# A change to a kernel

A Trainium2 kernel in raw Bass. Each change is traced through the code before it is run; then its result is given, and at the end why.

## The inputs

The reference program's inputs, by name, type and shape:

~~~text
x: float32 [4, 512, 128]
cond_1024: float32 [4, 128]
ctx_1024: float32 [4, 77, 128]
mask_BxS2_bf1: bool [4, 77]
mask_SxS_bk0: bool [512, 512]
L0_xcond_adaLN_W: float32 [128, 1152]
L0_xcond_adaLN_b: float32 [1152]
L0_xcond_norm1_w: float32 [128]
L0_xcond_qkv_W: float32 [128, 384]
L0_xcond_attn_out_W: float32 [128, 128]
L0_xcond_normc_w: float32 [128]
L0_xcond_cq_W: float32 [128, 128]
L0_xcond_ck_W: float32 [128, 128]
L0_xcond_cv_W: float32 [128, 128]
L0_xcond_co_W: float32 [128, 128]
L0_xcond_norm2_w: float32 [128]
L0_xcond_mlp_W1: float32 [128, 512]
L0_xcond_mlp_b1: float32 [512]
L0_xcond_mlp_W2: float32 [512, 128]
L0_xcond_mlp_b2: float32 [128]
L1_xcond_w_ada: float32 [128, 1152]
L1_xcond_b_ada: float32 [1152]
L1_xcond_w_qkv: float32 [128, 384]
L1_xcond_b_qkv: float32 [384]
L1_xcond_w_so: float32 [128, 128]
L1_xcond_b_so: float32 [128]
L1_xcond_w_q: float32 [128, 128]
L1_xcond_b_q: float32 [128]
L1_xcond_w_kv: float32 [128, 256]
L1_xcond_b_kv: float32 [256]
L1_xcond_w_co: float32 [128, 128]
L1_xcond_b_co: float32 [128]
L1_xcond_w_m1: float32 [128, 1024]
L1_xcond_b_m1: float32 [1024]
L1_xcond_w_m2: float32 [512, 128]
L1_xcond_b_m2: float32 [128]
L2_xcond_Wq: float32 [128, 128]
L2_xcond_bq: float32 [128]
L2_xcond_Wkv: float32 [128, 256]
L2_xcond_bkv: float32 [256]
L2_xcond_Wp: float32 [128, 128]
L2_xcond_bp: float32 [128]
L2_xcond_Wss_q: float32 [128, 256]
L2_xcond_bss_q: float32 [256]
L2_xcond_Wss_kv: float32 [128, 256]
L2_xcond_bss_kv: float32 [256]
L3_xcond_ada_w: float32 [128, 768]
L3_xcond_ada_b: float32 [768]
L3_xcond_qkv_w: float32 [128, 384]
L3_xcond_qkv_b: float32 [384]
L3_xcond_self_o_w: float32 [128, 128]
L3_xcond_self_o_b: float32 [128]
L3_xcond_norm2_g: float32 [128]
L3_xcond_norm2_b: float32 [128]
L3_xcond_q_w: float32 [128, 128]
L3_xcond_q_b: float32 [128]
L3_xcond_kv_w: float32 [128, 256]
L3_xcond_kv_b: float32 [256]
L3_xcond_cross_o_w: float32 [128, 128]
L3_xcond_cross_o_b: float32 [128]
L3_xcond_mlp_w1: float32 [128, 512]
L3_xcond_mlp_b1: float32 [512]
L3_xcond_mlp_w2: float32 [512, 128]
L3_xcond_mlp_b2: float32 [128]
~~~

## The kernel

This version passes the check below. Parts that the changes do not touch are left out, as marked.

~~~python
import numpy as np
import concourse.bass as bass
from concourse import mybir
from contextlib import ExitStack
f32, bf16, u8 = mybir.dt.float32, mybir.dt.bfloat16, mybir.dt.uint8
ALU, ACT, AX = mybir.AluOpType, mybir.ActivationFunctionType, mybir.AxisListType
B, L, C, H, D, LC = 4, 512, 128, 16, 8, 77
PT = 128
NT = L // PT
G = 4
ITEMS = B * (H // G)
COMBOS = 6
KR = D * COMBOS
MASK0 = KR + 3
SCALE = float(np.float32(1.0) / np.sqrt(np.float32(D)))
NEG = -float(2 ** 100)
LOW = -3.0e38
SHIFT = 32
WIN = 64
ADA = [("L0_xcond_adaLN_W", 9), ("L1_xcond_w_ada", 9), ("L2_xcond_Wss_q", 2), ("L2_xcond_Wss_kv", 2),
       ("L3_xcond_ada_w", 6)]
WTS = [("L0_xcond_qkv_W", 3), ("L0_xcond_attn_out_W", 1), ("L0_xcond_cq_W", 1), ("L0_xcond_ck_W", 1),
# ... lines 23 to 28 left out
VECS = [("L0_xcond_adaLN_b", 9), ("L0_xcond_norm1_w", 1), ("L0_xcond_normc_w", 1), ("L0_xcond_norm2_w", 1),
# ... lines 30 to 34 left out
GATES = [("L0_xcond_adaLN_b", 2), ("L0_xcond_adaLN_b", 5), ("L0_xcond_adaLN_b", 8), ("L1_xcond_b_ada", 2),
         ("L1_xcond_b_ada", 5), ("L1_xcond_b_ada", 8), ("L3_xcond_ada_b", 2), ("L3_xcond_ada_b", 5)]
ROWS = [("L0_xcond_mlp_b2", 0), ("L1_xcond_b_qkv", 2), ("L1_xcond_b_so", 0), ("L1_xcond_b_kv", 1),
# ... lines 38 to 40 left out
def starts(table):
    at, n = {}, 0
    for name, k in table:
        at[name] = n
        n += k
    return at, n
ADA_AT, N_ADA = starts(ADA)
WTS_AT, N_WTS = starts(WTS)
VEC_AT, N_VEC = starts(VECS)
N_W0 = WTS_AT["L1_xcond_w_qkv"]
PHASES = [
# ... lines 52 to 67 left out
EPS = [1e-5, 1e-5, 1e-5, 1e-6, 1e-6, 1e-6, 1e-5, 1e-6, 1e-6, 1e-6]
LN_KV = 10
SELF, WINDOW, CROSS = "self", "window", "cross"
ATTS = [dict(kind=SELF, mask=True), dict(kind=CROSS, kc=0, mask=True), dict(kind=WINDOW),
        dict(kind=CROSS, kc=1, topk=True), dict(kind=CROSS, kc=2), dict(kind=SELF), dict(kind=CROSS, kc=3)]
CONTEXT = [("L0_xcond_ck_W", 0, "L0_xcond_cv_W", 0, None, None),
# ... lines 74 to 76 left out
BIAS = 64
for a in ATTS:
    a["KT"] = NT if a["kind"] == SELF else 1
    a["KP"] = LC if a["kind"] == CROSS else PT
    a["CM"] = NT * G if a["kind"] == SELF else 4
    a["LA"] = 2 if a["kind"] == SELF else 3
chunks = units = loads = 0
for k, a in enumerate(ATTS):
    a["k"], a["item0"], a["m0"], a["u0"] = k, BIAS + ITEMS * k, BIAS + chunks, BIAS + units
    a["t0"] = BIAS + 2 * units
    a["selfs"] = sum(x["kind"] == SELF for x in ATTS[:k])
    own = 16 if a["kind"] == CROSS and a.get("mask") else 0
# ... lines 89 to 91 left out
    a["mask_rows"] = {0: 32, 2: 48, 3: 64}.get(k, 0)
    chunks += ITEMS * a["CM"]
    units += ITEMS * a["KT"]
def with_(key):
    return [p for p, ph in enumerate(PHASES) if ph.get(key)]
STEP = {"ln": list(range(len(PHASES))), "post": with_("post"), "q": with_("proj"), "kv": with_("kv"),
        "mlp": with_("mlp")}
def nth(step, p, s):
    return B * STEP[step].index(p) + s + 1
def mlp_chunks(p):
    return 2 * NT if PHASES[p]["mlp"][5] else NT
def nth_chunk(p, s, c):
    return sum(B * mlp_chunks(x) for x in STEP["mlp"] if x < p) + s * mlp_chunks(p) + c + 1
def parts_written(p, s):
    return sum(16 * (6 if PHASES[x].get("kv") else 3) for x in STEP["q"] if x <= p)
def build(nc, x, ctx_in, mask_kv, mask_ss, ada, wts, vecs, gate_rows, bias_rows, rope, ident_in, side_in, out):
    stack = ExitStack()
    with stack:
        def sb(name, shape, dt=f32):
            return stack.enter_context(nc.sbuf_tensor(name, shape, dt))
        def sem(name):
            return stack.enter_context(nc.semaphore(name))
        q_scr = nc.dram_tensor("q_scr", (B, C, COMBOS, L), bf16, kind="Internal").ap()
        k_scr = nc.dram_tensor("k_scr", (B, C, COMBOS, L), bf16, kind="Internal").ap()
        c_scr = nc.dram_tensor("c_scr", (len(CONTEXT), B, C, COMBOS, LC), bf16, kind="Internal").ap()
        q_rows = q_scr.rearrange("b (g h d) s t -> (b g) (d s) h t", g=G, h=G)
        k_rows = k_scr.rearrange("b (g h d) s t -> (b g) (d s) h t", g=G, h=G)
        c_rows = [c_scr[l].rearrange("b (g h d) s t -> (b g) (d s) h t", g=G, h=G) for l in range(len(CONTEXT))]
        X = sb("X", [PT, B, NT, C])
        W = sb("W", [C, N_WTS, C])
        COL = sb("COL", [C, N_VEC])
        BROW = sb("BROW", [1, len(ROWS), C])
        ONES = sb("ONES", [1, PT])
        GATE = sb("GATE", [PT, len(GATES), B, C])
        SCSH = sb("SCSH", [C, 2, 11, B])
        IDF = sb("IDF", [PT, PT])
        IDB = sb("IDB", [PT, PT], bf16)
        IDNEG = sb("IDNEG", [PT, PT], bf16)
        SIDE = sb("SIDE", [4, L], bf16)
        SELM = sb("SELM", [PT, G, PT], bf16)
        MROW = sb("MROW", [2, B, LC], bf16)
        WROT = sb("WROT", [C, 2, C])
        QS = sb("QS", [PT, 4, G, L], bf16)
        KS = sb("KS", [PT, 4, G, L], bf16)
        ZERO = sb("ZERO", [3, L], bf16)
        P = sb("P", [PT, 2, G, L])
        UT = P
        V = sb("V", [PT, B, NT, H, D + 1])
        VC = sb("VC", [LC, len(CONTEXT), B, H, D + 1])
        VG = sb("VG", [PT, 4, NT, G, 32])
        OTS = sb("OTS", [PT, 2, L])
        ON = sb("ON", [PT, B, NT, C])
        SHARE = sb("SHARE", [PT, 6144], bf16)
        COS = SHARE[:, 0:1024].bitcast(f32)
        SIN = SHARE[:, 1024:2048].bitcast(f32)
        MASKN = SHARE[:, 2048:4096].rearrange("p (t k) -> p t k", t=NT)
        MASKT = SHARE[:, 4096:6144].rearrange("p (t k) -> p t k", t=NT)
        REST = SHARE[:, 0:4 * NT * G * LC].rearrange("p (u t h k) -> p u t h k", u=4, t=NT, h=G)
        XN = sb("XN", [PT, 2, NT, C])
        HT = sb("HT", [C, 2, L + SHIFT])
        OT_ = sb("OT_", [C, 2, L])
        TMP = sb("TMP", [PT, NT, C])
        RA = sb("RA", [C, 2, L])
        PARTS = sb("PARTS", [C, 2, 2, 3, L], bf16)
        V8 = sb("V8", [PT, 4, NT, G, 8])
        V8B = sb("V8B", [PT, G, 8])
        TK = sb("TK", [PT, NT, G, LC])
        JUNK = sb("JUNK", [PT, 2, L], bf16)
        MRES = sb("MRES", [PT, 2, NT, G])
        MP = sb("MP", [PT, 4, NT, G, 3], bf16)
        MTS = sb("MTS", [PT, 4, L], bf16)
        RC = sb("RC", [PT, 2, NT, G])
        STAT = sb("STAT", [PT, NT, 6])
        MV = sb("MV", [PT, NT, 2])
        VE = sb("VE", [PT, NT])
        RSTD = sb("RSTD", [PT, 2, NT])
        HALF = sb("HALF", [PT, NT])
        COND = sb("COND", [C, 3, B])
        PF = P[:, :, :, :].rearrange("p a b c -> p (a b c)")
        ADAW = PF[:, 0:N_WTS * 0 + 28 * C].rearrange("p (n c) -> p n c", c=C)
        CTX = OTS[0:LC, 0, :].rearrange("p (b c) -> p b c", b=B)
        CTN = OTS[0:LC, 1, :].rearrange("p (b c) -> p b c", b=B)
        CXT = RA[:, 0, 0:B * LC]
        CZT = RA[:, 1, 0:B * LC]
        CREST = TMP[:, :, :].rearrange("p a b -> p (a b)")[:, 0:B * LC]
        CREP = ON[:, 0:2, :, :]
        VROW = XN[:, 0, 0, :]
        GROW = XN[0:1, 1, :, :].rearrange("p a b -> p (a b)")
        MSKU = ON[:, 2, :, :].rearrange("p a b -> p (a b)").bitcast(u8).rearrange("p (t k) -> p t k", t=NT)
        MKU = ON[0:2, 3, 0, :].bitcast(u8)[:, 0:B * LC]
        GROWS = HT[0:1, :, :].rearrange("p a b -> p (a b)")[:, 0:len(GATES) * C].rearrange("p (n c) -> p n c", c=C)
        bank = [stack.enter_context(nc.psum_tensor(f"bank{i}", [PT, 512], f32)) for i in range(2)]
        ST = [stack.enter_context(nc.psum_tensor(f"scoresT{i}", [PT, 2, 512], f32)) for i in range(2)]
        b6 = stack.enter_context(nc.psum_tensor("bank6", [PT, 512], f32))
        b7 = stack.enter_context(nc.psum_tensor("bank7", [PT, 512], f32))
        bk = [bank[0][:, :], bank[1][:, :], ST[0][:, 0, :], ST[0][:, 1, :], ST[1][:, 0, :], ST[1][:, 1, :],
              b6[:, :], b7[:, :]]
        ld_vec, ld_id, ld_ada, ld_grow, ld_brow, ld_w0, ld_w1, ld_rope, ld_mask, ld_ctx, ld_side = (
            sem(f"ld_{n}") for n in ("vec", "id", "ada", "grow", "brow", "w0", "w1", "rope", "mask", "ctx", "side"))
        ld_x = [sem(f"ld_x{s}") for s in range(B)]
        consts, set_pe, set_act, set_dve, set_pool = (
            sem(n) for n in ("consts", "set_pe", "set_act", "set_dve", "set_pool"))
        ctx_k_dma = [sem(f"ctx_k_dma{l}") for l in range(len(CONTEXT))]
        dve_step, pool_step = sem("dve_step"), sem("pool_step")
        on_turned, ot_ready, out_done, post_added = (sem(n) for n in ("on_turned", "ot_ready", "out_done", "post_added"))
        stats_ready, rstd_ready, xn_ready, xn_turned, h_ready = (
            sem(n) for n in ("stats_ready", "rstd_ready", "xn_ready", "xn_turned", "h_ready"))
        proj_q, proj_k, proj_v, v_ready = (sem(n) for n in ("proj_q", "proj_k", "proj_v", "v_ready"))
        q_roped = sem("q_roped")
        part1 = [sem("q_part1"), sem("k_part1")]
        rest1 = [sem("q_rest1"), sem("k_rest1")]
        part2 = [sem("q_part2"), sem("k_part2")]
        part3 = [sem("q_part3"), sem("k_part3")]
        scratch_written = [sem(f"scratch_written{s}") for s in range(B)]
        up_done, act_done, glu_done, down_done, mlp_added = (
            sem(n) for n in ("up_done", "act_done", "glu_done", "down_done", "mlp_added"))
        stored = sem("stored")
        m_scored, m_reduced, max_split, max_turned, max_copied = (
            sem(n) for n in ("m_scored", "m_reduced", "max_split", "max_turned", "max_copied"))
        t_scored, exp_done, vg_ready, pv_done, ot_copied, o_turned, o_inverted, o_normed = (
            sem(n) for n in ("t_scored", "exp_done", "vg_ready", "pv_done", "ot_copied", "o_turned", "o_inverted",
                             "o_normed"))
        loaded = [sem(f"loaded{u}") for u in range(4)]
        mask_rows = sem("mask_rows")
        max_rows = [sem(f"max_rows{u}") for u in range(4)]
        top_read, rest_marked = sem("top_read"), sem("rest_marked")
        pool_gate, dve_gate = sem("pool_gate"), sem("dve_gate")
        def wt(name, chunk=0):
            return W[:, WTS_AT[name] + chunk, :]
        def col(name, chunk=0):
            i = VEC_AT[name] + chunk
            return COL[:, i:i + 1]
        def brow(name, chunk=0):
            return BROW[0:1, ROWS.index((name, chunk)), :]
        def w_ready(eng, name):
            eng.wait_ge(ld_w0 if WTS_AT[name] < N_W0 else ld_w1, 16)
        def items(eng, body):
            with eng.Fori(0, B - 1) as it:
                for u in range(G):
                    body(it, u, False)
            for u in range(G):
                body(B - 1, u, True)
        def att_over(eng, k, *sems):
            a = ATTS[k]
            for s in sems:
                if s is exp_done:
                    eng.wait_ge(exp_done, a["t0"] + 2 * ITEMS * a["KT"])
                elif s is o_normed:
                    eng.wait_ge(o_normed, a["item0"] + ITEMS)
                elif s is m_reduced:
                    eng.wait_ge(m_reduced, a["m0"] + ITEMS * a["CM"])
                elif s is pv_done:
                    eng.wait_ge(pv_done, a["u0"] + ITEMS * a["KT"])
                elif s is o_turned:
                    eng.wait_ge(o_turned, a["item0"] + ITEMS)
        def h_last_read(eng, p, s):
            if "mlp" in PHASES[p]:
                eng.wait_ge(up_done, nth_chunk(p, s, mlp_chunks(p) - 1))
            elif PHASES[p].get("kv"):
                eng.wait_ge(proj_v, nth("kv", p, s))
            else:
                eng.wait_ge(proj_q, nth("q", p, s))
        def att_of(p):
            return PHASES[p - 1].get("att") if p else None
        block = stack.enter_context(nc.Block())
        @block.sync
        def _(sp):
            sp.dma_start(VROW[0:N_VEC, :], vecs).then_inc(ld_vec, 16)
            sp.dma_start(IDF[:, :], ident_in).then_inc(ld_id, 16)
            sp.dma_start(X[:, 0, :, :], x[0].rearrange("(t p) c -> p t c", p=PT)).then_inc(ld_x[0], 16)
            sp.dma_start(ADAW, ada).then_inc(ld_ada, 16)
            sp.dma_start(GROWS, gate_rows).then_inc(ld_grow, 16)
            sp.dma_start(W[:, 0:N_W0, :], wts[:, 0:N_W0, :]).then_inc(ld_w0, 16)
            sp.dma_start(CTX, ctx_in.rearrange("b k c -> k b c")).then_inc(ld_ctx, 16)
            sp.dma_start(BROW[0:1, :, :], bias_rows).then_inc(ld_brow, 16)
            for s in range(1, B):
                sp.dma_start(X[:, s, :, :], x[s].rearrange("(t p) c -> p t c", p=PT)).then_inc(ld_x[s], 16)
            sp.dma_start(SHARE[:, 0:2048].bitcast(f32), rope).then_inc(ld_rope, 16)
            sp.dma_start(MSKU, mask_ss.rearrange("(t p) k -> p t k", p=PT)).then_inc(ld_mask, 16)
            sp.dma_start(MKU, mask_kv.rearrange("b k -> (b k)")[None, :].broadcast_to([2, B * LC])
                         ).then_inc(ld_mask, 16)
            sp.dma_start(TMP[0:4, :, :].rearrange("p a b -> p (a b)"), side_in).then_inc(ld_side, 16)
            sp.dma_start(W[:, N_W0:N_WTS, :], wts[:, N_W0:N_WTS, :]).then_inc(ld_w1, 16)
            RUNS = {0: [(0, 3, None), (3, 2, None), (5, 1, None)],
                    1: [(0, 3, 0), (3, 2, 1), (5, 1, 2)]}
            def write_parts(dst, parts, side, done):
                for first, n, one in RUNS[side]:
                    src = parts[:, 0:n] if one is None else parts[:, one:one + 1].broadcast_to(
                        [C, n] + list(parts.shape[2:]))
                    sp.dma_start(dst[:, first:first + n], src).then_inc(done, 16)
            def context_parts(l):
                sp.wait_ge(set_dve, CTX_K_DVE[l])
                sp_parts = PARTS[:, 0, l % 2, :, 0:B * LC].rearrange("c s (b k) -> c s b k", b=B)
                for first, n, one in RUNS[1]:
                    for b in range(B):
                        sp.dma_start(c_scr[l, b, :, first:first + n, :],
                                     sp_parts[:, one:one + 1, b, :].broadcast_to([C, n, LC])
                                     ).then_inc(ctx_k_dma[l], 16)
            for l in range(len(CONTEXT)):
                context_parts(l)
            def phase(p):
                ph = PHASES[p]
                for s in range(B):
                    if not ph.get("proj"):
                        continue
                    for side in range(2 if ph.get("kv") else 1):
                        sp.wait_ge(part3[side], nth("kv" if side else "q", p, s))
                        write_parts((k_scr if side else q_scr)[s], PARTS[:, s % 2, side], side, scratch_written[s])
            def load(a, it, u, zero):
                item = bass.ds(it * G + u, 1)
                keys = L if a["kind"] != CROSS else LC
                rows = k_rows if a["kind"] != CROSS else c_rows[a["kc"]]
                sp.dma_start(QS[0:KR, u, :, :], q_rows[item].rearrange("o r h t -> r (o h) t")).then_inc(loaded[u], 16)
                sp.dma_start(KS[0:KR, u, :, 0:keys],
                             rows[item].rearrange("o r h t -> r (o h) t")).then_inc(loaded[u], 16)
                if a["kind"] == CROSS and a.get("mask"):
                    sp.dma_start(KS[MASK0:MASK0 + 2, u, :, 0:LC],
                                 MROW[:, bass.ds(it, 1), :].broadcast_to([2, G, LC])).then_inc(loaded[u], 16)
                if zero:
                    sp.dma_start(QS[KR:KR + 3, u, :, :], ZERO[:, None, :].broadcast_to([3, G, L])).then_inc(loaded[u], 16)
            def attention(a, p):
# ... lines 313 to 330 left out
                def max_to_q(it, u):
                    it, u = (it, u) if u < G else (it + 1, u - G)
                    sp.wait_ge(max_copied, it * G + (a["item0"] + u + 1))
                    for h in range(G):
                        sp.dma_start(QS[KR:KR + 3, u, h, :], MTS[3 * h:3 * h + 3, u, :]).then_inc(max_rows[u], 16)
                def step(it, u, last):
                    if a["kind"] == SELF and not (last and u == G - 1):
                        max_to_q(it, u + 1)
                    if not last:
                        sp.wait_ge(t_scored, it * (2 * G * a["KT"]) + (a["t0"] + 2 * a["KT"] * (u + 1)))
                        load(a, it + 1, u, a["kind"] == SELF)
# ... lines 342 to 354 left out
        def _(pe):
# ... lines 356 to 398 left out
            for l, (kw, kc, vw, vc, kb, vb) in enumerate(CONTEXT):
# ... lines 400 to 405 left out
                for b in range(B):
                    o = bk[5][0:LC, b * C:b * C + C]
                    if vb:
                        pe.matmul(o, ONES[0:1, 0:LC], brow(vb, 1), start=True, stop=False)
                    mm = pe.matmul(o, src[:, b * LC:b * LC + LC], wt(vw, vc), start=not vb, stop=True)
                mm.then_inc(set_pe, 1)
            pe.wait_ge(set_dve, CTX_K_DVE[-1])
            pe.wait_ge(set_act, CTX_V_ACT[-1])
            pe.wait_ge(consts, N_CONSTS)
            def entry(p):
                k = att_of(p)
                if k is not None:
                    att_over(pe, k, m_reduced, exp_done, o_normed)
                elif p:
                    pe.wait_ge(mlp_added, nth("mlp", p - 1, B - 1))
            def post(p, s):
# ... lines 422 to 431 left out
                for t in range(NT):
                    o = bk[1][:, t * C:t * C + C]
                    if bias:
                        pe.matmul(o, ONES[0:1, 0:PT], brow(bias), start=True, stop=False)
                    mm = pe.matmul(o, OT_[:, s % 2, t * PT:t * PT + PT], wt(name), start=not bias, stop=True)
                mm.then_inc(out_done, 1)
            def turn_xn(p, s):
                pe.wait_ge(xn_ready, nth("ln", p, s))
                if s >= 1:
                    pe.wait_ge(h_ready, nth("ln", p, s - 1))
                for t in range(NT):
                    mm = pe.transpose(bk[2][:, t * PT:t * PT + PT], XN[:, s % 2, t, :], IDF[:, :])
                mm.then_inc(xn_turned, 1)
                pe.wait_ge(h_ready, nth("ln", p, s))
            def project(p, s):
# ... lines 447 to 457 left out
                mm.then_inc(proj_q, 1)
                if not ph.get("kv"):
                    return
                if s >= 1:
# ... lines 462 to 468 left out
                for t in range(NT):
                    o = bk[7][:, t * C:t * C + C]
                    if bias:
                        pe.matmul(o, ONES[0:1, 0:PT], brow(bias, 2), start=True, stop=False)
                    mm = pe.matmul(o, h[:, t * PT:t * PT + PT], wt(name, 2), start=not bias, stop=True)
                mm.then_inc(proj_v, 1)
            def mlp(p, s):
# ... lines 476 to 500 left out
            def phase(p):
                entry(p)
                for s in range(B + 1):
                    if s < B and "post" in PHASES[p]:
                        post(p, s)
                    if s >= 1:
                        turn_xn(p, s - 1)
                        (mlp if "mlp" in PHASES[p] else project)(p, s - 1)
            def attention(a, p):
                KT, KP, CM, LA, kind = a["KT"], a["KP"], a["CM"], a["LA"], a["kind"]
                masked, topk = a.get("mask"), a.get("topk")
                pe.wait_ge(part3[0], nth("q", p, B - 1))
# ... lines 513 to 520 left out
                def m_scores(it, u, c):
# ... lines 522 to 524 left out
                    if topk:
                        pe.wait_ge(top_read, it * (G * CM) + (BIAS + CM * u + c - 1))
                    else:
                        pe.wait_ge(m_reduced, it * (G * CM) + (a["m0"] + CM * u + c - 1))
                    o = bank[c % 2]
                    if kind == SELF:
# ... lines 531 to 543 left out
                def turn_max(it, u):
                    it, u = (it, u) if u < G else (it + 1, u - G)
                    pe.wait_ge(max_split, it * G + (a["item0"] + u + 1))
                    for qt in range(NT):
                        mm = pe.transpose(b7[:, :].bitcast(bf16)[0:3 * G, qt * PT:qt * PT + PT],
                                          MP[:, u, qt, :, :].rearrange("p h s -> p (h s)"), IDB[:, :])
                    mm.then_inc(max_turned, 1)
                def t_scores(it, u, kt, pr):
# ... lines 552 to 558 left out
                    for x in range(2):
                        h = 2 * pr + x
                        o = ST[pr][0:KP, x, :]
                        if kind == SELF:
                            mm = pe.matmul(o, KS[:, u, h, kt * PT:kt * PT + PT], QS[:, u, h, :],
                                           start=True, stop=not masked)
                            if masked:
                                mm = pe.matmul(o, IDB[:, :], MASKT[:, kt, :], start=False, stop=True)
                            continue
                        pe.matmul(o, SELM[:, h, 0:KP], MTS[:, u, :], start=True, stop=False)
                        if kind == WINDOW:
# ... lines 570 to 573 left out
                            continue
                        mm = pe.matmul(o, KS[:, u, h, 0:LC], QS[:, u, h, :], start=False, stop=not topk)
                        if topk:
                            for qt in range(NT):
# ... lines 578 to 594 left out
                def turn_out(it, u, prior):
                    back = 1 if prior else 0
                    pe.wait_ge(ot_copied, it * G + (a["item0"] + u + 1 - back))
                    for qt in range(NT):
                        mm = pe.transpose(b7[:, qt * PT:qt * PT + PT], OTS[:, (u - back) % 2, qt * PT:qt * PT + PT],
                                          IDF[:, :])
                    mm.then_inc(o_turned, 1)
                def b7_free(it, u, maxes, outs):
                    pe.wait_ge(max_copied, it * G + (a["item0"] + u + maxes))
                    pe.wait_ge(o_normed, it * G + (a["item0"] + u + outs))
                def item(it, u, last, first=False):
                    left = G - u if last else 2 * G
                    per = CM // KT
                    for kt in range(KT):
                        def m(c):
                            if left > LA:
                                m_scores(it, u + LA, kt * per + c)
                        def t(pr):
                            if kt + 1 < KT:
                                t_scores(it, u, kt + 1, pr)
                            elif left > 1:
                                t_scores(it, u + 1, 0, pr)
# ... lines 617 to 625 left out
                        m(3)
                        if kt == 0 and not first:
                            b7_free(it, u, LA if left > LA - 1 else left, -1)
                            turn_out(it, u, True)
                for u in range(LA):
                    for c in range(CM):
                        m_scores(0, u, c)
                for u in range(LA - 1):
# ... lines 634 to 641 left out
            def with_first(eng, a, item):
                for u in range(G):
                    item(0, u, False, first=(u == 0))
                with eng.Fori(1, B - 1) as it:
                    for u in range(G):
                        item(it, u, False)
                for u in range(G):
                    item(B - 1, u, True)
# ... lines 650 to 654 left out
        def _(act):
            ACT_ID, ACT_EXP = ACT.Identity, ACT.Exp
            for s in (exp_done, ot_copied, max_copied):
                act.sem_inc(s, BIAS)
            act.preload_act_table(ACT_EXP)
            act.wait_ge(set_pe, 1)
# ... lines 661 to 692 left out
            def post(p, s):
                act.wait_ge(on_turned, nth("post", p, s))
                if s >= 2:
                    act.wait_ge(out_done, nth("post", p, s - 2))
                if PHASES[p - 1].get("roll"):
                    act.activation(OT_[:, s % 2, SHIFT:L], bk[0][:, 0:L - SHIFT], ACT.Copy)
                    act.activation(OT_[:, s % 2, 0:SHIFT], bk[0][:, L - SHIFT:L], ACT.Copy).then_inc(ot_ready, 1)
                else:
                    act.activation(OT_[:, s % 2, :], bk[0], ACT.Copy).then_inc(ot_ready, 1)
            def scaled(p, s):
                ln = PHASES[p]["ln"]
                sc, sh = SCSH[:, 0, ln, s:s + 1], SCSH[:, 1, ln, s:s + 1]
                act.wait_ge(xn_turned, nth("ln", p, s))
                if p or s >= 2:
                    h_last_read(act, *((p, s - 2) if s >= 2 else (p - 1, s + 2)))
                if PHASES[p].get("roll"):
                    act.activation(HT[:, s % 2, L:L + SHIFT], bk[2][:, 0:SHIFT], ACT_ID, scale=sc, bias=sh)
                act.activation(HT[:, s % 2, 0:L], bk[2], ACT_ID, scale=sc, bias=sh).then_inc(h_ready, 1)
# ... lines 711 to 736 left out
            def mlp(p, s):
                w1, b1, _, _, _, glu = PHASES[p]["mlp"]
                for j in range(NT):
                    act.wait_ge(up_done, nth_chunk(p, s, 2 * j if glu else j))
                    if s >= 2:
                        act.wait_ge(down_done, nth("mlp", p, s - 2))
                    i = 2 * j if glu else j
                    act.activation(UT[:, s % 2, j, :], bk[3 + i % 4], ACT.Silu if glu else ACT.Gelu_apprx_tanh,
                                   bias=col(b1, j)).then_inc(act_done, 1)
            def phase(p):
                for s in range(B + 1):
                    if s < B and "post" in PHASES[p]:
                        post(p, s)
                    if s >= 1:
                        scaled(p, s - 1)
                        (mlp if "mlp" in PHASES[p] else first_parts)(p, s - 1)
            def attention(a, p):
                KT, KP, LA, kind = a["KT"], a["KP"], a["LA"], a["kind"]
                act.preload_act_table(ACT_EXP)
                def exps(it, u, kt):
                    n = KT * u + kt
                    for pr in range(2):
                        act.wait_ge(t_scored, it * (2 * G * KT) + (a["t0"] + 2 * n + pr + 1))
                        act.wait_ge(pv_done, it * (G * KT) + (a["u0"] + n - 1))
                        act.activation(P[0:KP, n % 2, 2 * pr:2 * pr + 2, :], ST[pr][0:KP, :, :], ACT_EXP, scale=SCALE
                                       ).then_inc(exp_done, 1)
                def copy_max(it, u):
                    it, u = (it, u) if u < G else (it + 1, u - G)
                    act.wait_ge(max_turned, it * G + (a["item0"] + u + 1))
                    act.wait_ge(t_scored, it * (2 * G * KT) + (a["t0"] + 2 * KT * (u - 3)))
                    act.activation(MTS[0:3 * G, u, :], b7[:, :].bitcast(bf16)[0:3 * G, 0:L], ACT.Copy
                                   ).then_inc(max_copied, 1)
                def copy_out(it, u):
                    act.wait_ge(pv_done, it * (G * KT) + (a["u0"] + KT * (u + 1)))
                    act.wait_ge(o_turned, it * G + (a["item0"] + u - 1))
                    act.activation(OTS[:, u % 2, :], b6[:, :], ACT.Copy).then_inc(ot_copied, 1)
                def item(it, u, last, first=False):
                    left = G - u if last else 2 * G
                    for kt in range(KT):
                        exps(it, u, kt)
                        if kt == 0:
                            if not first:
                                copy_out(it, u - 1)
                            if left > LA - 1:
                                copy_max(it, u + LA - 1)
                for u in range(LA - 1):
                    copy_max(0, u)
                for u in range(G):
                    item(0, u, False, first=(u == 0))
                with act.Fori(1, B - 1) as it:
                    for u in range(G):
                        item(it, u, False)
                for u in range(G):
                    item(B - 1, u, True)
                copy_out(B - 1, G - 1)
            for p in range(len(PHASES)):
                phase(p)
                if "att" in PHASES[p]:
                    attention(ATTS[PHASES[p]["att"]], p)
        @block.vector
        def _(dve):
            steps = [0]
            def link(i):
                steps[0] += 1
                i.then_inc(dve_step, 1)
                dve.wait_ge(dve_step, steps[0])
            for s in (m_reduced, o_inverted, o_normed, top_read):
                dve.sem_inc(s, BIAS)
            cond = COL[:, VEC_AT["cond_1024"]:VEC_AT["cond_1024"] + B]
            dve.wait_ge(ld_id, 16)
            dve.tensor_copy(IDB[:, :], IDF[:, :])
            dve.tensor_scalar(IDNEG[:, :], IDF[:, :], NEG, None, ALU.mult)
            for tile in (QS[32:64, :, :, :], QS[64:PT, :, :, :], KS[64:PT, :, :, :]):
                dve.memset(tile.rearrange("p a b c -> p (a b c)").bitcast(f32), 0.0)
            dve.memset(VG[:, :, :, :, :], 0.0)
            dve.wait_ge(set_act, 2)
            dve.tensor_copy(COND[:, 0, :], cond)
            link(dve.tensor_scalar(COND[:, 1, :], COND[:, 1, :], 1.0, None, ALU.add))
            link(dve.reciprocal(COND[:, 1, :], COND[:, 1, :]))
            dve.tensor_tensor(COND[:, 2, :], cond, COND[:, 1, :], ALU.mult).then_inc(set_dve, 1)
            dve.wait_ge(set_dve, DVE_COND)
            dve.tensor_copy(CREP[:, 0, :, :], COND[:, 0, :][:, :, None].broadcast_to([C, B, C]))
            dve.tensor_copy(CREP[:, 1, :, :], COND[:, 2, :][:, :, None].broadcast_to([C, B, C])
                            ).then_inc(set_dve, 1)
            dve.wait_ge(ld_mask, 32)
            dve.tensor_scalar(MROW[:, :, :].rearrange("p b k -> p (b k)"), MKU, -NEG, NEG, ALU.mult,
                              ALU.add)
            dve.tensor_scalar(MASKN, MSKU, -NEG, NEG, ALU.mult, ALU.add).then_inc(set_dve, 1)
            dve.wait_ge(set_pe, 2)
            mod = bk[1].rearrange("p (n b) -> p n b", b=B)
            def put(kind, ln, ada_name, chunk, bias_name, plus=0.0):
                return dve.tensor_scalar(SCSH[:, kind, ln, :], mod[:, ADA_AT[ada_name] + chunk, :],
                                         col(bias_name, chunk), plus, ALU.add, ALU.add)
            for j, w in enumerate(("L0_xcond_norm1_w", "L0_xcond_normc_w", "L0_xcond_norm2_w")):
                put(1, j, "L0_xcond_adaLN_W", 3 * j, "L0_xcond_adaLN_b")
                link(put(0, j, "L0_xcond_adaLN_W", 3 * j + 1, "L0_xcond_adaLN_b", 1.0))
                dve.tensor_scalar(SCSH[:, 0, j, :], SCSH[:, 0, j, :], col(w), None, ALU.mult)
                put(1, 3 + j, "L1_xcond_w_ada", 3 * j, "L1_xcond_b_ada")
                put(0, 3 + j, "L1_xcond_w_ada", 3 * j + 1, "L1_xcond_b_ada", 1.0)
            for ln, ada_name, bias_name in ((6, "L2_xcond_Wss_q", "L2_xcond_bss_q"),
                                            (LN_KV, "L2_xcond_Wss_kv", "L2_xcond_bss_kv")):
                put(0, ln, ada_name, 0, bias_name, 1.0)
                put(1, ln, ada_name, 1, bias_name)
            for ln, chunk in ((7, 0), (9, 3)):
                put(1, ln, "L3_xcond_ada_w", chunk, "L3_xcond_ada_b")
                put(0, ln, "L3_xcond_ada_w", chunk + 1, "L3_xcond_ada_b", 1.0)
            dve.tensor_copy(SCSH[:, 0, 8, :], col("L3_xcond_norm2_g").broadcast_to([C, B]))
            dve.tensor_copy(SCSH[:, 1, 8, :], col("L3_xcond_norm2_b").broadcast_to([C, B])
                            ).then_inc(set_dve, 1)
            dve.wait_ge(ld_w0, 16)
            for i in range(2):
                w = wt("L0_xcond_qkv_W", i).rearrange("p (h d) -> p h d", d=D)
                r = WROT[:, i, :].rearrange("p (h d) -> p h d", d=D)
                dve.tensor_scalar(r[:, :, 0:D // 2], w[:, :, D // 2:D], -1.0, None, ALU.mult)
                last = dve.tensor_copy(r[:, :, D // 2:D], w[:, :, 0:D // 2])
            last.then_inc(set_dve, 1)
            dve.wait_ge(ld_ctx, 16)
            for b in range(B):
                i = dve.bn_stats(STAT[0:LC, b, :], CTX[:, b, :])
            link(i)
            for b in range(B):
                i = dve.bn_aggr(MV[0:LC, b, :], STAT[0:LC, b, :])
            i.then_inc(set_dve, 1)
# ... lines 860 to 881 left out
            def post(p, s):
                gate = PHASES[p]["post"][2]
                dve.wait_ge(out_done, nth("post", p, s))
                ps = bk[1].rearrange("p (t c) -> p t c", t=NT)
                if gate is None:
                    dve.tensor_tensor(X[:, s, :, :], ps, X[:, s, :, :], ALU.add).then_inc(post_added, 1)
                else:
                    link(dve.tensor_tensor(TMP[:, :, :], ps,
                                           GATE[:, gate, s, :][:, None, :].broadcast_to([PT, NT, C]), ALU.mult))
                    dve.tensor_tensor(X[:, s, :, :], TMP[:, :, :], X[:, s, :, :], ALU.add).then_inc(post_added, 1)
                dve.wait_ge(post_added, nth("post", p, s))
            def stats(p, s):
                if p == 0:
                    dve.wait_ge(ld_x[s], 16)
                if p or s:
                    dve.wait_ge(xn_ready, nth("ln", p, s) - 1)
                    dve.wait_ge(rstd_ready, nth("ln", p, s) - 1)
                for t in range(NT):
                    i = dve.bn_stats(STAT[:, t, :], X[:, s, t, :])
                link(i)
                for t in range(NT):
                    i = dve.bn_aggr(MV[:, t, :], STAT[:, t, :])
                i.then_inc(stats_ready, 1)
            def normalise(p, s):
                dve.wait_ge(rstd_ready, nth("ln", p, s))
                if p or s >= 2:
                    dve.wait_ge(xn_turned, nth("ln", p, s) - 2)
                dve.wait_ge(stats_ready, nth("ln", p, s))
                for t in range(NT):
                    i = dve.tensor_scalar(XN[:, s % 2, t, :], X[:, s, t, :], MV[:, t, 0:1], RSTD[:, s % 2, t:t + 1],
                                          ALU.subtract, ALU.mult)
                i.then_inc(xn_ready, 1)
# ... lines 914 to 945 left out
            def mlp(p, s):
                w1, b1, _, _, gate, glu = PHASES[p]["mlp"]
                if glu:
                    for j in range(NT):
                        dve.wait_ge(act_done, ACT_FROM[p] + NT * s + j + 1)
                        dve.wait_ge(up_done, nth_chunk(p, s, 2 * j + 1))
                        dve.scalar_tensor_tensor(out=UT[:, s % 2, j, :], in0=bk[3 + (2 * j + 1) % 4],
                                                 scalar=col(b1, NT + j), in1=UT[:, s % 2, j, :], op0=ALU.add,
                                                 op1=ALU.mult).then_inc(glu_done, 1)
                dve.wait_ge(down_done, nth("mlp", p, s))
                ps = bk[7].rearrange("p (t c) -> p t c", t=NT)
                link(dve.tensor_tensor(TMP[:, :, :], ps, GATE[:, gate, s, :][:, None, :].broadcast_to([PT, NT, C]),
                                       ALU.mult))
                dve.tensor_tensor(X[:, s, :, :], TMP[:, :, :], X[:, s, :, :], ALU.add).then_inc(mlp_added, 1)
                dve.wait_ge(mlp_added, nth("mlp", p, s))
            def phase(p):
                for s in range(B + 1):
                    if s < B:
                        if "post" in PHASES[p]:
                            post(p, s)
                        stats(p, s)
                        normalise(p, s)
                    if s >= 1:
                        (mlp if "mlp" in PHASES[p] else rests)(p, s - 1)
            def attention(a, p):
                KT, CM, kind = a["KT"], a["CM"], a["kind"]
                def reduce(it, u, c, first=False):
                    it, u = (it, u) if u < G else (it + 1, u - G)
                    if c == 0:
                        dve.wait_ge(max_split, it * G + (a["item0"] + u - 3))
                    if a.get("topk"):
                        top16(it, u, c, first)
                        return
                    dve.wait_ge(m_scored, it * (G * CM) + (a["m0"] + CM * u + c + 1))
                    ps = bank[c % 2]
                    if kind == SELF:
                        h, qt = c // NT, c % NT
                        o = V8[:, u, qt, h, 0:1]
                        if a.get("mask"):
                            dve.wait_ge(m_reduced, it * (G * CM) + (a["m0"] + CM * u + c - 1))
                            dve.sem_inc(dve_gate, 1)
                            i = dve.tensor_tensor_reduce(JUNK[:, c % 2, :], ps[:, :], MASKN[:, qt, :], 1.0, LOW,
                                                         ALU.add, ALU.max, o)
                        else:
                            i = dve.tensor_reduce(o, ps[:, :], AX.X, ALU.max)
                    elif kind == WINDOW:
                        i = dve.tensor_reduce(V8[:, u, :, c, 0], ps[:, :].rearrange("p (t k) -> p t k", t=NT), AX.X,
                                              ALU.max)
                    else:
                        i = dve.tensor_reduce(V8[:, u, c, :, 0], ps[:, :].rearrange("p (h k) -> p h k", h=G)[:, :, 0:LC],
                                              AX.X, ALU.max)
                    i.then_inc(m_reduced, 1)
                def top16(it, u, c, first):
                    ps = bank[c % 2][:, :].rearrange("p (h k) -> p h k", h=G)
                    dve.wait_ge(m_scored, it * (G * CM) + (a["m0"] + CM * u + c + 1))
                    dve.sem_inc(dve_gate, 1)
                    dve.wait_ge(rest_marked, it * (G * CM) + (BIAS + CM * u + c - 3))
                    dve.sem_inc(dve_gate, 1)
                    for h in range(G):
                        dve.max(V8[:, u, c, h, :], ps[:, h, 0:LC])
                    if not first:
                        for h in range(G):
                            dve.max(V8B[:, h, :], TK[:, (c - 1) % NT, h, :])
                    dve.drain()
                    for h in range(G):
                        i = dve.match_replace(TK[:, c, h, :], V8[:, u, c, h, :], ps[:, h, 0:LC], LOW)
                    i.then_inc(top_read, 1)
                    if not first:
                        for h in range(G):
                            i = dve.match_replace(TK[:, (c - 1) % NT, h, :], V8B[:, h, :], TK[:, (c - 1) % NT, h, :],
                                                  LOW)
                        i.then_inc(m_reduced, 1)
                    dve.drain()
                def top16_end():
                    for h in range(G):
                        dve.max(V8B[:, h, :], TK[:, NT - 1, h, :])
                    dve.drain()
                    for h in range(G):
                        i = dve.match_replace(TK[:, NT - 1, h, :], V8B[:, h, :], TK[:, NT - 1, h, :], LOW)
                    i.then_inc(m_reduced, 1)
                def norm(it, u):
                    dve.wait_ge(o_turned, it * G + (a["item0"] + u + 1))
                    ps = b7[:, :].rearrange("p (t h d) -> p t h d", t=NT, h=G)
                    dve.reciprocal(RC[:, u % 2, :, :], ps[:, :, :, D]).then_inc(o_inverted, 1)
                    dve.wait_ge(o_inverted, it * G + (a["item0"] + u + 1))
                    b, g = (it, u) if u >= 0 else (it - 1, G - 1)
                    o = ON[:, bass.ds(b, 1), :, g * G * D:(g + 1) * G * D].rearrange(
                        "p o t (h d) -> p (o t) h d", d=D)
                    dve.tensor_tensor(o, ps[:, :, :, 0:D],
                                      RC[:, u % 2, :, :][:, :, :, None].broadcast_to([PT, NT, G, D]), ALU.mult
                                      ).then_inc(o_normed, 1)
                def item(it, u, last, first=False):
                    left = G - u if last else 2 * G
                    for kt in range(KT):
                        if left > a["LA"]:
                            for c in range(kt * CM // KT, (kt + 1) * CM // KT):
                                reduce(it, u + a["LA"], c)
                            if a.get("topk") and last:
                                top16_end()
                        if kt == 0 and not first:
                            norm(it, u - 1)
                for u in range(a["LA"]):
                    for c in range(CM):
                        reduce(0, u, c, first=(u == c == 0))
                for u in range(G):
                    item(0, u, False, first=(u == 0))
                with dve.Fori(1, B - 1) as it:
                    for u in range(G):
                        item(it, u, False)
                for u in range(G):
                    item(B - 1, u, True)
                norm(B - 1, G - 1)
            for p in range(len(PHASES)):
                phase(p)
                if "att" in PHASES[p]:
                    attention(ATTS[PHASES[p]["att"]], p)
        @block.gpsimd
        def _(pool):
            def fill(tile, value):
                pool.memset(tile, value).then_inc(consts, 1)
                pool.drain()
            fill(ONES[:, :], 1.0)
            fill(HALF[:, :], -0.5)
            fill(ZERO[:, :], 0.0)
            fill(MTS[:, :, :], 1.0)
            fill(V[:, :, :, :, :], 1.0)
            fill(VC[:, :, :, :, :], 1.0)
            fill(KS[32:64, :, :, :], -1.0)
            pool.memset(SELM[:, :, :], 0.0).then_inc(pool_step, 1)
            pool.wait_ge(pool_step, 1)
            for s in range(3):
                i = pool.affine_select(out=SELM[:, :, :], in_=SELM[:, :, :], compare_op=ALU.not_equal, fill=-1.0,
                                       base=-s, pattern=[[-3, G], [0, PT]], channel_multiplier=1).then_inc(pool_step, 1)
                pool.wait_ge(pool_step, 2 + s)
            pool.drain().then_inc(consts, 1)
            for s in (vg_ready, max_split, rest_marked):
                pool.sem_inc(s, BIAS)
            steps = [4]
            def link(i):
                steps[0] += 1
                i.then_inc(pool_step, 1)
                pool.wait_ge(pool_step, steps[0])
            def rsqrt(var, dst, tmp, half, eps):
                link(pool.tensor_scalar(tmp, var, eps, None, ALU.add))
                return pool.tensor_tensor(dst, tmp, half, ALU.pow)
# ... lines 1091 to 1094 left out
            def phase(p):
                for s in range(B):
                    pool.wait_ge(stats_ready, nth("ln", p, s))
                    if p or s >= 2:
                        pool.wait_ge(xn_ready, nth("ln", p, s) - 2)
                    if p or s:
                        pool.wait_ge(rstd_ready, nth("ln", p, s) - 1)
                    rsqrt(MV[:, :, 1], RSTD[:, s % 2, :], VE[:, :], HALF[:, :], EPS[p]).then_inc(rstd_ready, 1)
            def attention(a, p):
                KT, KP, CM, kind = a["KT"], a["KP"], a["CM"], a["kind"]
                if PHASES[p].get("kv"):
                    pool.wait_ge(v_ready, nth("kv", p, B - 1))
                else:
                    pool.wait_ge(set_act, CTX_V_ACT[a["kc"]])
                    pool.wait_ge(pv_done, a["u0"])
                    pool.drain()
                    pool.memset(VG[64:PT, :, :, :, :], 0.0)
                    pool.drain()
                def step(it, u, last):
                    pool.wait_ge(pv_done, it * (G * KT) + (a["u0"] + KT * (u - 3)))
                    pool.sem_inc(pool_gate, 1)
                    b = bass.ds(it, 1)
                    if kind == CROSS:
# ... lines 1118 to 1124 left out
                    if a.get("topk"):
                        pool.wait_ge(t_scored, it * (2 * G * KT) + (a["t0"] + 2 * KT * (u - 3)))
                        pool.sem_inc(pool_gate, 1)
                        for c in range(CM):
                            pool.wait_ge(m_reduced, it * (G * CM) + (a["m0"] + CM * u + c + 1))
                            pool.sem_inc(pool_gate, 1)
                            pool.tensor_scalar(REST[:, u, c, :, :], TK[:, c, :, :], LOW, None, ALU.is_gt
                                               ).then_inc(rest_marked, 1)
                    pool.wait_ge(m_reduced, it * (G * CM) + (a["m0"] + CM * (u + 1)))
                    pool.sem_inc(pool_gate, 1)
                    pool.wait_ge(max_turned, it * G + (a["item0"] + u - 3))
                    pool.sem_inc(pool_gate, 1)
                    mx = V8[:, u, :, :, 0]
                    pool.tensor_copy(MP[:, u, :, :, 0], mx)
                    pool.drain()
                    pool.tensor_tensor(MRES[:, 0, :, :], mx, MP[:, u, :, :, 0], ALU.subtract)
                    pool.drain()
                    pool.tensor_copy(MP[:, u, :, :, 1], MRES[:, 0, :, :])
                    pool.drain()
                    pool.tensor_tensor(MP[:, u, :, :, 2], MRES[:, 0, :, :], MP[:, u, :, :, 1], ALU.subtract
                                       ).then_inc(max_split, 1)
# ... lines 1146 to 1148 left out
            for s in (m_scored, max_turned, t_scored, pv_done, o_turned):
                pool.sem_inc(s, BIAS)
            for p in range(len(PHASES)):
                phase(p)
                if "att" in PHASES[p]:
                    attention(ATTS[PHASES[p]["att"]], p)
DVE_COND, DVE_REP, DVE_MASK, DVE_SCSH, DVE_ROT, DVE_CSTAT, DVE_CTXN, DVE_SIDE = range(1, 9)
CTX_K_DVE = [DVE_SIDE + 2 * (l + 1) for l in range(len(CONTEXT))]
ACT_GATE = 2
ACT_MASK = ACT_GATE + len(GATES)
ACT_CTX = ACT_MASK + NT
CTX_ACT = ACT_CTX + 2
CTX_V_ACT = [CTX_ACT + 3 * l + 2 for l in range(len(CONTEXT))]
CTX_PE = 2 + len(GATES) + NT + 2
N_CONSTS = 8
ACT_FROM = {p: sum(B * NT for x in STEP["mlp"] if x < p) for p in STEP["mlp"]}
def prior_write(p, s):
    if s >= 2:
        return s - 2, parts_written(p, s - 2)
    i = STEP["q"].index(p)
    return (s + 2, parts_written(STEP["q"][i - 1], s + 2)) if i else None
def kernel(**inputs):
# ... lines 1171 to 1173 left out
    def chunked(name, n):
        w = np.asarray(inputs[name])
        return w.reshape(C, n, C) if w.shape[0] == C else w.reshape(n, C, C).transpose(1, 0, 2)
    def vec(name, chunk):
        return np.asarray(inputs[name]).reshape(-1, C)[chunk]
# ... lines 1179 to 1182 left out
    table = [np.tile(fn(angle).astype(np.float32).T, (H, 2)) for fn in (np.cos, np.sin)]
# ... lines 1184 to 1197 left out
    args = [nc.dram_tensor(k, v.shape, mybir.dt.from_np(v.dtype), kind="ExternalInput").ap()
            for k, v in arrays.items()]
    o = nc.dram_tensor("out_0", (B, L, C), f32, kind="ExternalOutput").ap()
# ... lines 1201 to 1203 left out
~~~

## The check

Each version is built for the chip and then run in the instruction-level simulator with its race detector on. The run must end, and the outputs must be finite and agree with the reference within bounds. A version can fail by a data race, a semaphore race, a deadlock, NaN or inf, wrong values, a read of memory that it has not written, or a refusal by the build. The simulator fills memory that was never written with NaN and refuses most reads of bytes that still belong to an earlier tile.

## Change 1, to the kernel above

~~~diff
--- before.py
+++ after.py
@@ -214,7 +214,7 @@
         loaded = [sem(f"loaded{u}") for u in range(4)]
         mask_rows = sem("mask_rows")
         max_rows = [sem(f"max_rows{u}") for u in range(4)]
-        top_read, rest_marked = sem("top_read"), sem("rest_marked")
+        top_found, top_read, rest_marked = sem("top_found"), sem("top_read"), sem("rest_marked")
         pool_gate, dve_gate = sem("pool_gate"), sem("dve_gate")
         def wt(name, chunk=0):
             return W[:, WTS_AT[name] + chunk, :]
@@ -800,7 +800,7 @@
                 steps[0] += 1
                 i.then_inc(dve_step, 1)
                 dve.wait_ge(dve_step, steps[0])
-            for s in (m_reduced, o_inverted, o_normed, top_read):
+            for s in (m_reduced, o_inverted, o_normed, top_found, top_read):
                 dve.sem_inc(s, BIAS)
             cond = COL[:, VEC_AT["cond_1024"]:VEC_AT["cond_1024"] + B]
             dve.wait_ge(ld_id, 16)
@@ -1002,21 +1002,31 @@
                     dve.wait_ge(rest_marked, it * (G * CM) + (BIAS + CM * u + c - 3))
                     dve.sem_inc(dve_gate, 1)
                     for h in range(G):
-                        dve.max(V8[:, u, c, h, :], ps[:, h, 0:LC])
-                    if not first:
+                        i = dve.max(V8[:, u, c, h, :], ps[:, h, 0:LC])
+                    i.then_inc(top_found, 1)
+                    n = CM * u + c
+                    if first:
+                        dve.sem_inc(top_found, 1)
+                    else:
+                        dve.wait_ge(top_read, it * (G * CM) + (BIAS + n))
+                        dve.sem_inc(dve_gate, 1)
                         for h in range(G):
-                            dve.max(V8B[:, h, :], TK[:, (c - 1) % NT, h, :])
-                    dve.drain()
+                            i = dve.max(V8B[:, h, :], TK[:, (c - 1) % NT, h, :])
+                        i.then_inc(top_found, 1)
+                    dve.wait_ge(top_found, it * (2 * G * CM) + (BIAS + 2 * n + 1))
+                    dve.sem_inc(dve_gate, 1)
                     for h in range(G):
                         i = dve.match_replace(TK[:, c, h, :], V8[:, u, c, h, :], ps[:, h, 0:LC], LOW)
                     i.then_inc(top_read, 1)
                     if not first:
+                        dve.wait_ge(top_found, it * (2 * G * CM) + (BIAS + 2 * n + 2))
+                        dve.sem_inc(dve_gate, 1)
                         for h in range(G):
                             i = dve.match_replace(TK[:, (c - 1) % NT, h, :], V8B[:, h, :], TK[:, (c - 1) % NT, h, :],
                                                   LOW)
                         i.then_inc(m_reduced, 1)
+                def top16_end():
                     dve.drain()
-                def top16_end():
                     for h in range(G):
                         dve.max(V8B[:, h, :], TK[:, NT - 1, h, :])
                     dve.drain()
~~~

### Trace

1. The hunks in order.
   - Hunk 1 adds the semaphore `top_found`.
   - Hunk 2 starts it at BIAS = 64 on the Vector queue.
   - Hunk 3, in `top16`, hangs increments of `top_found` on the last `max` into V8 and the last `max` into V8B. On the first trip a `sem_inc` replaces the second of these.
   - Hunk 3 also adds waits on `top_read` and `top_found`, removes the drain between the `max` and `match_replace` groups, and moves the closing drain to the start of `top16_end`. Buffers: V8, V8B, TK, and `bank[c % 2]`.

2. Space and operands. One more semaphore is allocated, and no tile grows. The counted printed names stay under the 256 semaphores on the core, of which some are reserved. The `max` and `match_replace` operands are those of the passing code, so no new operand needs checking.

3. Counts of `top_read`. CM = 4 and G = 4, so n = 4u + c and one outer trip is 16 steps. Step n waits for `it*16 + 64 + n`.
   - n = 1 waits for 65, given by step 0.
   - n = 15 waits for 79, given by steps 0..14.
   - it = 1, u = 0, c = 0 waits for 80, given by all 16 steps of trip 0.

   Only ATTS[3] has `topk`, so BIAS alone is the right base. Every increment awaited is issued earlier on the same queue, so this wait cannot block for ever. `reduce` folds u ≥ 4 into it + 1, which keeps n in 0..15.

4. Counts of `top_found`. Each step adds two: 64 + 2n before step n, then 2n + 1 after the V8 group and 2n + 2 after the V8B group.
   - Step 1 waits for 67, then 68.
   - Step 15 waits for 95 and 96.
   - The next trip starts from 64 + 32 and waits for 97 at n = 0; `it * (2 * G * CM)` = 32 agrees.
   - The last value is 64 + 128 = 192.

   `first` holds only for u = c = 0 in the opening loop, and there the added `sem_inc` keeps the count. No deadlock follows from the arithmetic.

5. Does each later wait name one producer? At n = 1 the value is 66 once step 0 is over, and 67 is due from the last V8 `max`. The V8B `max` would bring 68. Both are engine instructions on the Vector queue, which the Trainium skill (PSUM page, engine against sequencer instructions) states to be strict FIFO, with attached updates firing on completion. So 67 comes from the V8 group.

6. The same question for n = 0. The lines are `i.then_inc(top_found, 1)`, then `dve.sem_inc(top_found, 1)`, then `dve.wait_ge(top_found, ...)` for 65. The value starts at 64. Two increments can each produce 65: the one attached to the fourth `max`, and the separate `sem_inc`. Is the `sem_inc` held until that `max` has completed? No wait and no drain stands between them. The same PSUM page classes semaphore operations as sequencer-only and says the sequencer waits only for prior instructions to be dispatched, so such an increment can fire while the engine instruction is still in flight. The 65 can therefore be reached by `sem_inc` alone, and the wait passes with the V8 `max` unfinished.

7. What follows the early pass. `match_replace(TK[:, 0, h, :], V8[:, 0, 0, h, :], ...)` reads V8 that the four `max` instructions have just written. The removed `dve.drain()` was the line that ordered this. The `dve_gate` increment adds no completion. The Trainium skill's VectorE page warns that a read after write on the same engine is not made safe by the pipeline flush and needs a semaphore. On the first trip the semaphore no longer proves the write, so both a wait that the `sem_inc` alone can meet and an unordered read after write remain.

8. TK through the new waits. At step n the V8B `max` reads `TK[:, (c - 1) % NT]`, written by the first `match_replace` of step n−1; `top_read` ≥ 64 + n covers that. The in-place `match_replace` later in step n follows the 2n + 2 wait, which covers the V8B it reads. Writing TK[c] at step n needs the Pool's read of step n−4 to be over; the unchanged `rest_marked` wait for 64 + n − 3 gives that. This part closes.

9. V8B as a single buffer. The in-place `match_replace` of step n reads V8B, and the `max` of step n + 1 overwrites it. Formerly the closing drain stood between. Now the wait of step n + 1 is on `top_read`, which the earlier `match_replace` (into TK[c]) raises, before the in-place one is issued. `m_reduced`, which marks the end of the in-place one, is not waited on here by the Vector queue, and `m_scored` is fed after `top_read` on the PE side. So this write after read rests on the FIFO alone; the skill does not say plainly whether the detector takes that as order. The passing code does wait in similar spots, such as `stats` waiting on `xn_ready` before it rewrites MV. This stays a possible data race from n = 1 to n = 2.

10. PSUM banks and the end. `ps` is read by `max` and the first `match_replace`; `top_read` is raised by the last of these, and `m_scores` waits on it for c − 1, so the bank is still released after its last read. `top16_end` now drains before its `max` of TK[NT−1], which covers the last `match_replace` into it and the last V8B read. Lines of `m_scores` are partly left out, but the wait needed is printed.

11. Weighing. Steady state counts hold, and no deadlock or refusal is expected. The first fault met is at n = 0: the wait for 65 can be met by the `sem_inc` alone, which nothing orders after the `max`, and that is present in the program on every schedule. The V8B reuse comes later and depends on how same-engine order is judged. The likely result is a semaphore race report on `top_found`, with a data race on V8 or V8B as the alternative.

Verdict before the run: it fails with a semaphore race (chance of passing: 27 in 100).

### Result

The version failed with a data race.

~~~text
RaceCondition: Single-core race (core 0)
READ(V8) without proper synchronization with prior op WRITE(V8) which is DVE instruction #1145, but this READ is only synchronized with DVE instructions through #1144.
Prior Instruction I-14474 : DVE Max out=[dt.float32@V8_set:[[512, 128], [1, 8]]] in=[dt.float32@bank0_set:[[512, 128], [1, 77]]] 
Current Instruction I-14481 : DVE MatchReplace out=[dt.float32@TK_set:[[1232, 128], [1, 77]]] in=[dt.float32@V8_set:[[512, 128], [1, 8]], dt.float32@bank0_set:[[512, 128], [1, 77]]] imm_value=-3e+38 
~~~

## Trying a fix

Steps 6 and 7 found it. The seven instruction numbers from Max I-14474 to MatchReplace I-14481 fit only `first`; write #1145 lies beyond #1144. The added `sem_inc` must follow the wait for 65. Step 9's V8B reuse lacks completion likewise; `m_reduced` supplies it.

~~~diff
--- before.py
+++ after.py
@@ -1006,8 +1006,8 @@
                     i.then_inc(top_found, 1)
                     n = CM * u + c
-                    if first:
-                        dve.sem_inc(top_found, 1)
-                    else:
+                    if not first:
                         dve.wait_ge(top_read, it * (G * CM) + (BIAS + n))
+                        dve.sem_inc(dve_gate, 1)
+                        dve.wait_ge(m_reduced, it * (G * CM) + (a["m0"] + n - 1))
                         dve.sem_inc(dve_gate, 1)
                         for h in range(G):
@@ -1016,4 +1016,6 @@
                     dve.wait_ge(top_found, it * (2 * G * CM) + (BIAS + 2 * n + 1))
                     dve.sem_inc(dve_gate, 1)
+                    if first:
+                        dve.sem_inc(top_found, 1)
                     for h in range(G):
                         i = dve.match_replace(TK[:, c, h, :], V8[:, u, c, h, :], ps[:, h, 0:LC], LOW)
~~~

At n = 0 only the last V8 `max` can bring 65; the moved `sem_inc` then brings 66, so later counts stand. Step n waits for `m0 + n - 1`, the count left by the in-place group of step n - 1: `m0` at n = 1, `m0 + 15` at the next trip's start. All setters come earlier on the queue, so no deadlock. The remaining risk is the 2n + 1 wait, which still relies on the V8 increment preceding the V8B one. Chance of passing: 83 in 100.

The patched version passed the check.

The run confirms that the moved `sem_inc` ends the reported race; the patched version was not run on a chip. It cures the fault. The added `m_reduced` wait was not tested alone, so its need is unproven. Step 0 has no in-place group, so at n = 1 the wait for `m0` already holds. The try's "seven instruction numbers" is a difference: inclusive, the span holds eight.

## Why change 1 failed

A wait proves a write complete only if its count cannot be reached before that write has completed; here only the increment on the last `max` could show this for all four. The PSUM page of the Trainium skill decides it: sequencer increments follow dispatch, not completion. Before the change, `dve.drain()` protected these lines. Harm on a chip is unclear: the VectorE page's stale reads vanished with one intervening DVE op, and here three stand between each pair, but other instructions were measured.

The trace in hindsight. Steps 6 and 7 found the exact lines and trip; step 11 foresaw the failure but ranked its kinds wrongly. It put a semaphore race first and the data race on V8 second, though step 7 had already named that memory pair. The run stopped at the pair, which stands behind the wait, and reported nothing on the wait itself.

Steps 3 and 4 recount correctly. Step 9's V8B overwrite, from n = 1 to n = 2, is a separate concern. No run tested whether the checker objects to it, because the patched version orders it with a wait on `m_reduced`.

To carry over. When a drain is replaced by a counted semaphore, check that no increment, such as a padding `sem_inc` on the first step, can supply the awaited value before the engine write has completed. If one can, look for the read and write left unordered behind that wait, since that memory pair may be what gets reported.
